# Macaron transformer layer: MoE feed-forward passes around a segmented memory attention pass

A Trainium2 kernel in raw Bass, and a series of changes to it. Each change is traced through the code, then its result is given.

`macaron` runs `ffn_pass` from the input to `x1`, `attention_pass` from `x1` to `x2`, and a second `ffn_pass` from `x2` to the output, each over all batches in turn. In each pass Sync loads `X` and stores `Y`, the Tensor engine writes the eight PSUM banks, Scalar and Vector empty them, and Pool sets constants and, in `ffn_pass`, splits the keys. `ffn_pass` overlaps the mixture-of-experts part of batch b with the attention part of batch b + 1 through `over_batches`. Explicit semaphores order the engines: most wait values are computed from the batch index, and the two `ffn_pass` calls share their semaphores, with `START = nth * B` carrying the counts on. For `Y`, `y_ready` counts the parts that Vector has finished and `y_stored` counts store DMAs at 16 each, plus 16 from a small Pool memset.

## The inputs

The reference program's inputs, by name, type and shape:

~~~text
L0_attn_x: float32 [8, 512, 256]
L0_attn_Wq: float32 [256, 512]
L0_attn_Wk: float32 [256, 512]
L0_attn_Wv: float32 [256, 512]
L0_attn_betas: float32 [1, 8, 1, 64]
L0_attn_Wo: float32 [512, 256]
L0_ffn_q_w: float32 [256, 256]
L0_ffn_q_b: float32 [256]
L0_ffn_k_w: float32 [256, 128]
L0_ffn_k_b: float32 [128]
L0_ffn_v_w: float32 [256, 128]
L0_ffn_v_b: float32 [128]
L0_ffn_o_w: float32 [256, 256]
L0_ffn_o_b: float32 [256]
L0_ffn_router_w: float32 [256, 8]
L0_ffn_router_b: float32 [8]
L0_ffn_w1: float32 [8, 256, 512]
L0_ffn_b1: float32 [8, 512]
L0_ffn_w2: float32 [8, 512, 256]
L0_ffn_b2: float32 [8, 256]
~~~

## The kernel

This version passes the check below. Parts that the changes do not touch are left out, as marked.

~~~python
from contextlib import ExitStack
import numpy as np
import concourse.bass as bass
from concourse import mybir
ALU = mybir.AluOpType
ACT = mybir.ActivationFunctionType
F32 = mybir.dt.float32
BF16 = mybir.dt.bfloat16
AX = mybir.AxisListType
P = 128
EPS = 1e-5
def wait(eng, sem, value):
    if not (isinstance(value, int) and value <= 0):
        eng.wait_ge(sem, value)
class Steps:
    def __init__(self, eng, sem, unit, per_unit):
        self.eng, self.sem, self.base, self.per_unit, self.n = eng, sem, unit * per_unit, per_unit, 0
    def own(self, instruction):
        instruction.then_inc(self.sem, 1)
        self.n += 1
        self.eng.wait_ge(self.sem, self.base + self.n)
    def end(self):
        assert self.n == self.per_unit, (self.n, self.per_unit)
def over_batches(eng, first, middle, last, start, n):
    first(start)
    with eng.Fori(start, start + n - 1) as b:
        middle(b)
    last(start + n - 1)
LN_STEPS = 7
# ... lines 30 to 48 left out
def ffn_pass(nc, new_sem, tag, nth, x_in, x_out, bank, ident, tri, w, scratch, dims):
    B, S, D, H, HD, KPH, E, F = dims
    T, DC, FC = S // P, D // P, F // P
    QUARTERS = 4
    HQ = H // QUARTERS
    PARTS = 3
    TERMS = [(0, 0), (1, 0), (2, 0), (0, 1), (1, 1), (0, 2)]
    K_MAX = 96
    K_EXP = K_MAX + PARTS
    PV_W = 32
    SC = H * T
    PER_Q = SC // QUARTERS
    NF = E * FC
    SCORE_SCALE = 1.0 / float(np.sqrt(KPH))
    OUT_SCALE = 0.5 * 0.3
    START = nth * B
    A_FRONT, A_SCM, A_POST = LN_STEPS + 3, 3 * QUARTERS, T + 14
    q_scr, k_scr, m_scr = scratch
    with ExitStack() as ctx:
        def sb(name, shape, dt=F32):
            return ctx.enter_context(nc.sbuf_tensor(f"{tag}_{name}", shape, dt))
        def sem(name):
            return new_sem(f"ffn_{name}")
        X = sb("x", [P, T, D])
        HS = sb("hs", [P, T, D])
        XR = sb("xr", [P, T, D])
        Y = sb("y", [P, T, D])
# ... lines 76 to 83 left out
        QS, KS = sb("QS", [K_EXP, H, S], BF16), sb("KS", [K_EXP, H, S], BF16)
        V = sb("V", [P, T, H, PV_W])
        M = sb("M", [P, T, H])
# ... lines 87 to 89 left out
        PT = sb("PT", [P, 8, S])
        PVS = sb("PVS", [P, QUARTERS, S])
        rec = sb("rec", [P, T, H])
        AO = sb("AO", [P, T, H * KPH])
        aoT = sb("aoT", [P, S])
        mlaT = sb("mlaT", [P, DC, S])
        L = sb("L", [P, T, E])
# ... lines 97 to 104 left out
        G = sb("G", [P, 2, S])
        OT = sb("OT", [P, DC, S])
        zero = sb("zero", [P, 1])
        x_loaded, xr_ready, y_ready, y_stored = sem("x_loaded"), sem("xr_ready"), sem("y_ready"), sem("y_stored")
        var_ready, sd_ready, hs_ready = sem("var_ready"), sem("sd_ready"), sem("hs_ready")
        hsT_filled, hsT_ready = sem("hsT_filled"), sem("hsT_ready")
# ... lines 111 to 125 left out
        h1_filled, gelu_ready, g_ready, g_used = sem("h1_filled"), sem("gelu_ready"), sem("g_ready"), sem("g_used")
        out_filled, ot_ready, nat_filled = sem("out_filled"), sem("ot_ready"), sem("nat_filled")
        dve_front, dve_scm, dve_post, pool_front = sem("dve_front"), sem("dve_scm"), sem("dve_post"), sem("pool_front")
        init = sem("init")
        INIT = 8 * (nth + 1)
        H1, C_BANK, OUT, SCM = bank[0:3], bank[3], bank[4:6], bank[6:8]
        SCE = [bank[2], bank[3], bank[6], bank[7]]
        PVB = bank[4:6]
        def scm_ring(a, n):
            return SCM[n % 2], a * QUARTERS * (PER_Q + 1) + n - 1
        block = ctx.enter_context(nc.Block())
        @block.sync
        def _(sp):
            def load(a):
                wait(sp, xr_ready, a)
                sp.dma_start(X[:, :, :], x_in[a - START].rearrange("(t p) d -> p t d", p=P)).then_inc(x_loaded, 16)
            def stacks(a):
                sp.wait_ge(q3_ready, a + 1)
                sp.dma_start(q_scr.rearrange("c r t -> r c t"), q3[:, :, :]).then_inc(split_stored, 16)
                sp.wait_ge(k3_ready, a + 1)
                sp.dma_start(k_scr.rearrange("c r t -> r c t"), k3[:, :, :]).then_inc(split_stored, 16)
                wait(sp, sce_filled, a * SC)
                sp.wait_ge(split_stored, a * 32 + 32)
                sp.wait_ge(init, INIT)
                for n, (i, j) in enumerate(TERMS):
                    at = slice(n * KPH, (n + 1) * KPH)
                    sp.dma_start(QS[at, :, :], q_scr[i].rearrange("(h k) t -> k h t", k=KPH)).then_inc(stacks_loaded, 16)
                    sp.dma_start(KS[at, :, :], k_scr[j].rearrange("(h k) t -> k h t", k=KPH)).then_inc(stacks_loaded, 16)
            def maxima(a):
                for q in range(QUARTERS):
                    sp.wait_ge(scm_drained, (a * QUARTERS + q + 1) * (PER_Q + 1))
                    sp.dma_start(m_scr[q], mT[:, :]).then_inc(m_stored, 16)
                    sp.wait_ge(m_stored, (a * QUARTERS + q) * 16 + 16)
                    sp.dma_start(QS[K_MAX:K_EXP, q * HQ:(q + 1) * HQ, :],
                                 m_scr[q].rearrange("(c h) t -> c h t", h=HQ)).then_inc(m_loaded[q], 16)
            def store(m):
                wait(sp, y_ready, 2 * m + 2)
                sp.dma_start(x_out[m - START].rearrange("(t p) d -> p t d", p=P), Y[:, :, :]).then_inc(y_stored, 16)
            def first(a):
                load(a)
                stacks(a)
                maxima(a)
            def middle(b):
                first(b + 1)
                store(b)
            over_batches(sp, first, middle, store, START, B)
            sp.wait_ge(y_stored, 16 * (START + B + 1))
            sp.wait_ge(m_stored, 16 * QUARTERS * (START + B))
            sp.wait_ge(split_stored, 32 * (START + B))
        @block.gpsimd
        def _(pool):
            pool.memset(QS[0:K_MAX, :, :], 0.0).then_inc(init, 1)
            pool.memset(KS[0:K_MAX, :, :], 0.0).then_inc(init, 1)
            pool.wait_ge(init, INIT - 6)
            pool.memset(KS[K_MAX:K_EXP, :, :], 1.0).then_inc(init, 1)
            pool.wait_ge(init, INIT - 5)
            pool.memset(V[:, :, :, :], 0.0).then_inc(init, 1)
            pool.memset(cT[:, :], 0.0).then_inc(init, 1)
            pool.memset(zero[:, :], 0.0).then_inc(init, 1)
            if nth == 0:
                pool.memset(Y[:, 0, 0:1], 0.0).then_inc(y_stored, 16)
            pool.wait_ge(init, INIT - 2)
            nothing = zero[:, :].to_broadcast([P, S])
            pool.memset(V[:, :, :, KPH:KPH + 1], 1.0).then_inc(init, 2)
            def split_k(a):
                s = Steps(pool, pool_front, a, 3)
                pool.wait_ge(k_ready, a + 1)
                wait(pool, split_stored, a * 32)
                s.own(pool.tensor_tensor(k3[:, 0, :], kf[:, :], nothing, ALU.add))
                s.own(pool.tensor_tensor(kres[:, :], kf[:, :], k3[:, 0, :], ALU.subtract))
                s.own(pool.tensor_tensor(k3[:, 1, :], kres[:, :], nothing, ALU.add))
                pool.tensor_tensor(k3[:, 2, :], kres[:, :], k3[:, 1, :], ALU.subtract).then_inc(k3_ready, 1)
                s.end()
            over_batches(pool, split_k, lambda b: split_k(b + 1), lambda m: None, START, B)
        @block.scalar
        def _(act):
            def front(a):
                act.wait_ge(var_ready, a + 1)
                act.activation(sd[:, :], ve[:, :], ACT.Sqrt).then_inc(sd_ready, 1)
                for c in range(DC):
                    act.wait_ge(hsT_filled, a * DC + c + 1)
                    act.activation(hsT[:, c, :], bank[c], ACT.Copy).then_inc(hsT_ready, 1)
                wait(act, q3_ready, a)
                act.wait_ge(q_filled, a + 1)
                act.activation(qf[:, :], bank[2][:, :], ACT.Identity, bias=w["q_bs"][:, 0:1],
                               scale=SCORE_SCALE).then_inc(q_ready, 1)
                wait(act, k3_ready, a)
                act.wait_ge(k_filled, a + 1)
                act.activation(kf[:, :], bank[3][:, :], ACT.Identity, bias=w["k_b"][:, 0:1]).then_inc(k_ready, 1)
            def moe(m):
                for e in range(E):
                    act.wait_ge(c_filled, m * E + e + 1)
                    wait(act, g_ready, m * NF + (e - 1) * FC) if e >= 2 else None
                    act.activation(Cb[:, e % 2, :], C_BANK[:, :], ACT.Copy).then_inc(cb_ready, 1)
                    for f in range(FC):
                        i = e * FC + f
                        act.wait_ge(h1_filled, m * NF + i + 1)
                        if i >= 2:
                            act.wait_ge(g_ready, m * NF + i - 1)
                        act.activation(Gt[:, i % 2, :], H1[i % 3][:, :], ACT.Gelu,
                                       bias=w["b1"][:, e, f:f + 1]).then_inc(gelu_ready, 1)
                act.wait_ge(out_filled, m + 1)
                for c in range(DC):
                    act.activation(OT[:, c, :], OUT[c][:, :], ACT.Copy).then_inc(ot_ready, 1)
            def exponentials(a):
                for i in range(SC):
                    act.wait_ge(sce_filled, a * SC + i + 1)
                    if i >= 8:
                        act.wait_ge(pv_used, a * SC + i - 7)
                    act.activation(PT[:, i % 8, :], SCE[i % 4][:, :], ACT.Exp).then_inc(probs_ready, 1)
            def post(a):
                act.wait_ge(aoT_filled, a + 1)
                act.activation(aoT[:, :], bank[4][:, :], ACT.Copy).then_inc(aoT_ready, 1)
                for c in range(DC):
                    act.wait_ge(mla_filled, a * DC + c + 1)
                    act.activation(mlaT[:, c, :], bank[6 + c][:, :], ACT.Identity,
                                   bias=w["o_b"][:, c:c + 1]).then_inc(mlaT_ready, 1)
                act.wait_ge(logits_ready, a + 1)
                act.activation(L[:, :, :], L[:, :, :], ACT.Exp).then_inc(ex_ready, 1)
                act.wait_ge(cT_filled, a + 1)
                act.activation(cT[0:E, :], bank[0][0:E, :], ACT.Copy).then_inc(cT_ready, 1)
            def first(a):
                front(a)
                exponentials(a)
                post(a)
            def middle(b):
                front(b + 1)
                moe(b)
                exponentials(b + 1)
                post(b + 1)
            act.wait_ge(init, INIT)
            over_batches(act, first, middle, moe, START, B)
        @block.vector
        def _(dve):
            def front(a):
# ... lines 261 to 263 left out
                dve.wait_ge(q_ready, a + 1)
                wait(dve, split_stored, a * 32)
                s.own(dve.tensor_copy(q3[:, 0, :], qf[:, :]))
                s.own(dve.tensor_tensor(qres[:, :], qf[:, :], q3[:, 0, :], ALU.subtract))
# ... lines 268 to 276 left out
            def maximum(a, q, j):
                n = q * (PER_Q + 1) + j
                scores, _ = scm_ring(a, n)
                dve.wait_ge(scm_filled, a * SC + q * PER_Q + j + 1)
                h, t = q * HQ + j // T, j % T
                dve.tensor_reduce(M[:, t, h:h + 1], scores[:, :], AX.X, ALU.max).then_inc(scm_drained, 1)
            def split_maxima(a, q, s):
                mq = M[:, :, q * HQ:(q + 1) * HQ]
                dve.wait_ge(scm_drained, a * QUARTERS * (PER_Q + 1) + q * (PER_Q + 1) + PER_Q)
                wait(dve, mT_filled, a * QUARTERS + q)
                s.own(dve.tensor_scalar(m3[:, :, 0, :], mq, -1.0, None, ALU.mult))
                s.own(dve.scalar_tensor_tensor(mres[:, :, :], mq, -1.0, m3[:, :, 0, :], ALU.mult, ALU.subtract))
                s.own(dve.tensor_copy(m3[:, :, 1, :], mres[:, :, :]))
                dve.tensor_tensor(m3[:, :, 2, :], mres[:, :, :], m3[:, :, 1, :], ALU.subtract).then_inc(m3_ready, 1)
            def evacuate_mT(a, q):
                n = q * (PER_Q + 1) + PER_Q
                scores, _ = scm_ring(a, n)
                dve.wait_ge(mT_filled, a * QUARTERS + q + 1)
                wait(dve, m_stored, (a * QUARTERS + q) * 16)
                dve.tensor_copy(mT[:, :], scores.bitcast(BF16)[0:PARTS * HQ, 0:S]).then_inc(scm_drained, 1)
            def quarter_step(a, q, j, s):
                if j < PER_Q:
                    maximum(a, q, j)
                else:
                    split_maxima(a, q, s)
                    evacuate_mT(a, q)
            def scale(m, i):
                if i % FC == 0:
                    dve.wait_ge(cb_ready, m * E + i // FC + 1)
                dve.wait_ge(gelu_ready, m * NF + i + 1)
                if i >= 2:
                    dve.wait_ge(g_used, m * NF + i - 1)
                dve.tensor_tensor(G[:, i % 2, :], Gt[:, i % 2, :], Cb[:, (i // FC) % 2, :],
                                  ALU.mult).then_inc(g_ready, 1)
            def moe(m, a):
                s = Steps(dve, dve_scm, a, A_SCM) if a is not None else None
                for i in range(NF):
                    scale(m, i)
                    if a is not None:
                        q, j = divmod(2 * i, PER_Q)
                        quarter_step(a, q, j, s)
                        quarter_step(a, q, j + 1, s)
                        if j + 2 == PER_Q:
                            quarter_step(a, q, PER_Q, s)
                if a is not None:
                    s.end()
                dve.wait_ge(y_stored, 16 * m + 16)
                dve.wait_ge(xr_ready, m + 1)
                for n in range(2):
                    dve.wait_ge(nat_filled, 2 * m + n + 1)
                    dve.scalar_tensor_tensor(Y[:, 2 * n:2 * n + 2, :].rearrange("p t d -> p (t d)"), bank[n][:, :],
                                             OUT_SCALE, XR[:, 2 * n:2 * n + 2, :].rearrange("p t d -> p (t d)"),
                                             ALU.mult, ALU.add).then_inc(y_ready, 1)
            def pv_out(a):
                for q in range(QUARTERS):
                    dve.wait_ge(pv_used, a * SC + (q + 1) * PER_Q)
                    dve.tensor_copy(PVS[:, q, :], PVB[q % 2][:, :]).then_inc(pvs_ready, 1)
            def post(a):
                s = Steps(dve, dve_post, a, A_POST)
                for t in range(T):
                    dve.wait_ge(pvT_filled, a * T + t + 1)
                    out = bank[t][:, :].rearrange("p (h c) -> p h c", c=PV_W)
                    s.own(dve.reciprocal(rec[:, t, :], out[:, :, KPH]))
                    dve.tensor_tensor(AO[:, t, :].rearrange("p (h k) -> p h k", k=KPH), out[:, :, 0:KPH],
                                      rec[:, t, :].unsqueeze(2).to_broadcast([P, H, KPH]),
                                      ALU.mult).then_inc(ao_ready, 1)
                dve.scalar_tensor_tensor(XR[:, :, :], HS[:, :, :], 0.5, X[:, :, :],
                                         ALU.mult, ALU.add).then_inc(xr_ready, 1)
                per_token = small[:, :].unsqueeze(2).to_broadcast([P, T, E])
                dve.wait_ge(router_filled, a + 1)
                s.own(dve.tensor_tensor(L[:, :, :], bank[5][:, 0:T * E].rearrange("p (t e) -> p t e", e=E),
                                        w["router_b"][:, :].unsqueeze(1).to_broadcast([P, T, E]), ALU.add))
                s.own(dve.tensor_reduce(small[:, :], L[:, :, :], AX.X, ALU.max))
                dve.tensor_tensor(L[:, :, :], L[:, :, :], per_token, ALU.subtract).then_inc(logits_ready, 1)
                dve.wait_ge(ex_ready, a + 1)
                s.own(dve.tensor_reduce(small[:, :], L[:, :, :], AX.X, ALU.add))
                s.own(dve.reciprocal(small[:, :], small[:, :]))
                s.own(dve.tensor_tensor(pr[:, :, :], L[:, :, :], per_token, ALU.mult))
                other = pr[:, :, :].unsqueeze(2).to_broadcast([P, T, E, E])
                this = pr[:, :, :].unsqueeze(3).to_broadcast([P, T, E, E])
                s.own(dve.tensor_tensor(gt[:, :, :, :], other, this, ALU.is_gt))
                s.own(dve.tensor_tensor(eq[:, :, :, :], other, this, ALU.is_equal))
                s.own(dve.tensor_tensor(eq[:, :, :, :], eq[:, :, :, :],
                                        tri[:, :, :].unsqueeze(1).to_broadcast([P, T, E, E]), ALU.mult))
                s.own(dve.tensor_tensor(gt[:, :, :, :], gt[:, :, :, :], eq[:, :, :, :], ALU.add))
                s.own(dve.tensor_reduce(rank[:, :, :], gt[:, :, :, :], AX.X, ALU.add))
                s.own(dve.scalar_tensor_tensor(comb[:, :, :], rank[:, :, :], 1.5, pr[:, :, :], ALU.is_lt, ALU.mult))
                s.own(dve.tensor_reduce(small[:, :], comb[:, :, :], AX.X, ALU.add))
                s.own(dve.tensor_scalar(small[:, :], small[:, :], 1e-8, None, ALU.add))
                s.own(dve.reciprocal(small[:, :], small[:, :]))
                dve.tensor_tensor(comb[:, :, :], comb[:, :, :], per_token, ALU.mult).then_inc(comb_ready, 1)
                s.end()
            def first(a):
                front(a)
                s = Steps(dve, dve_scm, a, A_SCM)
                for q in range(QUARTERS):
                    for j in range(PER_Q + 1):
                        quarter_step(a, q, j, s)
                s.end()
                pv_out(a)
                post(a)
            def middle(b):
                front(b + 1)
                moe(b, b + 1)
                pv_out(b + 1)
                post(b + 1)
            dve.wait_ge(init, INIT)
            over_batches(dve, first, middle, lambda m: moe(m, None), START, B)
        @block.tensor
        def _(pe):
# ... lines 387 to 425 left out
            def quarter_step(a, q, j):
                if j < PER_Q:
                    score_for_max(a, q, j)
                else:
                    turn_maxima(a, q)
# ... lines 431 to 433 left out
                def second(i):
                    e, f = divmod(i, FC)
                    pe.wait_ge(g_ready, m * NF + i + 1)
                    for c in range(DC):
                        last = pe.matmul(OUT[c][:, :], w["w2"][:, e, f, c * P:(c + 1) * P], G[:, i % 2, :],
                                         start=(i == 0), stop=False)
                    last.then_inc(g_used, 1)
# ... lines 441 to 473 left out
                def score(i):
                    q, j = divmod(i, PER_Q)
                    t, h = j // HQ, q * HQ + j % HQ
                    if j == 0:
                        pe.wait_ge(m_loaded[q], a * 16 + 16)
                    if i >= 4:
                        pe.wait_ge(probs_ready, a * SC + i - 3)
                    pe.matmul(SCE[i % 4][:, :], KS[0:K_EXP, h, t * P:(t + 1) * P], QS[0:K_EXP, h, :],
                              start=True, stop=True).then_inc(sce_filled, 1)
# ... lines 483 to 500 left out
            def post(a, m):
                pe.wait_ge(pvs_ready, (a + 1) * QUARTERS)
                if m is not None:
                    pe.wait_ge(y_ready, 2 * m + 2)
                for t in range(T):
                    for q in range(QUARTERS):
# ... lines 507 to 527 left out
            def first(a):
                front(a)
                for q in range(QUARTERS):
                    for j in range(PER_Q + 1):
                        quarter_step(a, q, j)
                exponentials(a)
                post(a, None)
            def middle(b):
                front(b + 1)
                moe(b, b + 1)
                exponentials(b + 1)
                post(b + 1, b)
            pe.wait_ge(init, INIT)
            over_batches(pe, first, middle, lambda m: moe(m, None), START, B)
def attention_pass(nc, new_sem, tag, x_in, x_out, bank, ident, ident_b, w, B, S, D, H, DK, LSEG):
    T, DC, NSEG, PAIRS = S // P, D // P, S // LSEG, H // 2
    HK = H * DK
    KC = HK // P
    VW = DK + 1
    SCALE = 1.0 / float(np.sqrt(DK))
    QK = 2 * PAIRS
    FRONT, PER_TILE = LN_STEPS, 9
    with ExitStack() as ctx:
        def sb(name, shape, dt=F32):
            return ctx.enter_context(nc.sbuf_tensor(f"{tag}_{name}", shape, dt))
        def sem(name):
            return new_sem(f"{tag}_{name}")
        X, HS, Y = sb("x", [P, T, D]), sb("hs", [P, T, D]), sb("y", [P, T, D])
        stats, mv = sb("stats", [P, T, 6]), sb("mv", [P, T, 2])
        ve, sd, rs = sb("ve", [P, T]), sb("sd", [P, T]), sb("rs", [P, T])
        carrier = sb("carrier", [P, 1])
        hsT = sb("hsT", [P, DC, S])
        qk = sb("qk", [P, QK, S])
        low = sb("low", [P, 2, S])
        ex = sb("ex", [P, 2, S])
        sqk = sb("sqk", [P, QK, S])
        sk = sb("sk", [P, T, HK])
        V = sb("V", [P, T, H, VW])
        MEM = sb("MEM", [P, NSEG, PAIRS, VW])
        SS = sb("SS", [P, 2, H, LSEG])
        mx, rr = sb("mx", [P, H]), sb("rr", [P, H])
        PB = sb("PB", [P, H, P])
        PBT = sb("PBT", [P, H, P])
        rz = sb("rz", [P, 2, PAIRS])
        AM = sb("AM", [P, HK])
        AL = sb("AL", [P, HK])
        AT = sb("AT", [P, HK])
        attT = sb("attT", [P, KC, P])
        x_loaded, y_ready, y_stored = sem("x_loaded"), sem("y_ready"), sem("y_stored")
        var_ready, sd_ready, hs_ready = sem("var_ready"), sem("sd_ready"), sem("hs_ready")
        hsT_filled, hsT_ready = sem("hsT_filled"), sem("hsT_ready")
        qk_filled, qk_ready, low_ready, ex_ready, sqk_ready = (
            sem("qk_filled"), sem("qk_ready"), sem("low_ready"), sem("ex_ready"), sem("sqk_ready"))
        v_filled, v_ready, sk_filled, sk_ready = sem("v_filled"), sem("v_ready"), sem("sk_filled"), sem("sk_ready")
        u_filled, mem_ready = sem("u_filled"), sem("mem_ready")
        s_filled, s_ready, e_ready, pb_ready = sem("s_filled"), sem("s_ready"), sem("e_ready"), sem("pb_ready")
        pbT_filled, pbT_ready = sem("pbT_filled"), sem("pbT_ready")
        l_filled, am_filled, at_ready = sem("l_filled"), sem("am_filled"), sem("at_ready")
        attT_filled, attT_ready, o_filled = sem("attT_filled"), sem("attT_ready"), sem("o_filled")
        dve_front, dve_tile = sem("dve_front"), sem("dve_tile")
        init = sem("init")
        INIT = 4
        RING = bank[2:6]
        block = ctx.enter_context(nc.Block())
        @block.sync
        def _(sp):
            with sp.Fori(0, B) as a:
                sp.dma_start(X[:, :, :], x_in[a].rearrange("(t p) d -> p t d", p=P)).then_inc(x_loaded, 16)
                wait(sp, y_ready, a * T + T)
                sp.dma_start(x_out[a].rearrange("(t p) d -> p t d", p=P), Y[:, :, :]).then_inc(y_stored, 16)
            sp.wait_ge(y_stored, 16 * (B + 1))
        @block.gpsimd
        def _(pool):
            pool.memset(PB[:, :, :], 0.0).then_inc(init, 1)
            pool.memset(Y[:, 0, 0:1], 0.0).then_inc(y_stored, 16)
            pool.memset(V[:, :, :, DK:VW], 1.0).then_inc(init, 1)
            pool.memset(MEM[:, 0, :, 0:DK], 0.0).then_inc(init, 1)
            pool.memset(MEM[:, 0, :, DK:VW], 1.0 / DK).then_inc(init, 1)
        @block.scalar
        def _(act):
            act.wait_ge(init, INIT)
            with act.Fori(0, B) as a:
                act.wait_ge(var_ready, a + 1)
                act.activation(sd[:, :], ve[:, :], ACT.Sqrt).then_inc(sd_ready, 1)
                for c in range(DC):
                    act.wait_ge(hsT_filled, a * DC + c + 1)
                    act.activation(hsT[:, c, :], bank[c], ACT.Copy).then_inc(hsT_ready, 1)
                for i in range(QK + 1):
                    if i < QK:
                        act.wait_ge(qk_filled, a * QK + i + 1)
                        act.activation(qk[:, i, :], RING[i % 4], ACT.Copy).then_inc(qk_ready, 1)
                    if i >= 1:
                        act.wait_ge(low_ready, a * QK + i)
                        if i >= 3:
                            act.wait_ge(sqk_ready, a * QK + i - 2)
                        act.activation(ex[:, (i - 1) % 2, :], low[:, (i - 1) % 2, :], ACT.Exp).then_inc(ex_ready, 1)
                for t in range(T):
                    act.wait_ge(v_filled, a * T + t + 1)
                    act.activation(V[:, t, :, 0:DK], RING[t].rearrange("p (h v) -> p h v", v=DK),
                                   ACT.Copy).then_inc(v_ready, 1)
                for t in range(T):
                    act.wait_ge(sk_filled, a * T + t + 1)
                    act.activation(sk[:, t, :], RING[t], ACT.Copy).then_inc(sk_ready, 1)
                for t in range(T):
                    act.wait_ge(s_ready, a * T + t + 1)
                    act.activation(SS[:, t % 2, :, :], SS[:, t % 2, :, :], ACT.Exp, scale=SCALE).then_inc(e_ready, 1)
                    act.wait_ge(pbT_filled, a * T + t + 1)
                    for n in range(2):
                        act.activation(PBT[:, n * PAIRS:(n + 1) * PAIRS, :].rearrange("p h i -> p (h i)"),
                                       bank[2 + n], ACT.Copy).then_inc(pbT_ready, 1)
                    act.wait_ge(attT_filled, a * T + t + 1)
                    act.activation(attT[:, :, :].rearrange("p c i -> p (c i)"), bank[5], ACT.Copy).then_inc(attT_ready, 1)
        @block.vector
        def _(dve):
            dve.wait_ge(init, INIT)
            with dve.Fori(0, B) as a:
                s = Steps(dve, dve_front, a, FRONT)
                dve.wait_ge(x_loaded, a * 16 + 16)
                layernorm(dve, s, X, HS, stats, mv, ve, sd, rs, T, var_ready, sd_ready, hs_ready, a, carrier[:, :])
                s.end()
                for i in range(QK + 1):
# ... lines 649 to 659 left out
                    if n >= 1:
                        dve.wait_ge(mem_ready, a * (NSEG - 1) + n)
                    dve.tensor_tensor(MEM[:, n + 1, :, :], MEM[:, n, :, :],
                                      bank[2 + n % 2][:, 0:PAIRS * VW].rearrange("p (h v) -> p h v", v=VW),
                                      ALU.add).then_inc(mem_ready, 1)
                s = Steps(dve, dve_tile, a, PER_TILE * T)
                for t in range(T):
                    dve.wait_ge(s_filled, a * T + t + 1)
                    if t >= 1:
                        dve.wait_ge(pbT_filled, a * T + t)
                    for n in range(2):
                        sc = bank[6 + n][:, 0:PAIRS * LSEG].rearrange("p (h j) -> p h j", j=LSEG)
                        last = dve.tensor_reduce(mx[:, n * PAIRS:(n + 1) * PAIRS], sc, AX.X, ALU.max)
                    s.own(last)
                    for n in range(2):
                        sc = bank[6 + n][:, 0:PAIRS * LSEG].rearrange("p (h j) -> p h j", j=LSEG)
                        last = dve.tensor_tensor(SS[:, t % 2, n * PAIRS:(n + 1) * PAIRS, :], sc,
                                                 mx[:, n * PAIRS:(n + 1) * PAIRS].unsqueeze(2).to_broadcast([P, PAIRS, LSEG]),
                                                 ALU.subtract)
                    last.then_inc(s_ready, 1)
                    dve.wait_ge(e_ready, a * T + t + 1)
                    s.own(dve.tensor_reduce(rr[:, :], SS[:, t % 2, :, :], AX.X, ALU.add))
                    s.own(dve.reciprocal(rr[:, :], rr[:, :]))
                    for n in range(2):
                        half = slice(n * LSEG, (n + 1) * LSEG)
                        last = dve.tensor_tensor(PB[half, :, half], SS[half, t % 2, :, :],
                                                 rr[half, :].unsqueeze(2).to_broadcast([LSEG, H, LSEG]), ALU.mult)
                    last.then_inc(pb_ready, 1)
                    dve.wait_ge(am_filled, a * T + t + 1)
                    by_head = AM[:, :].rearrange("p (c two v) -> p two c v", two=2, v=DK)
                    for n in range(2):
                        am = bank[n][:, 0:PAIRS * VW].rearrange("p (c v) -> p c v", v=VW)
                        last = dve.reciprocal(rz[:, n, :], am[:, :, DK])
                    s.own(last)
                    for n in range(2):
                        am = bank[n][:, 0:PAIRS * VW].rearrange("p (c v) -> p c v", v=VW)
                        last = dve.tensor_tensor(by_head[:, n, :, :], am[:, :, 0:DK],
                                                 rz[:, n, :].unsqueeze(2).to_broadcast([P, PAIRS, DK]), ALU.mult)
                    s.own(last)
                    s.own(dve.tensor_tensor(AM[:, :], AM[:, :], w["gate"][:, :], ALU.mult))
                    dve.wait_ge(l_filled, a * T + t + 1)
                    s.own(dve.tensor_tensor(AL[:, :], bank[4], w["omg"][:, :], ALU.mult))
                    if t >= 1:
                        dve.wait_ge(attT_filled, a * T + t)
                    dve.tensor_tensor(AT[:, :], AM[:, :], AL[:, :], ALU.add).then_inc(at_ready, 1)
                    if t == 0:
                        dve.wait_ge(y_stored, a * 16 + 16)
                    dve.wait_ge(o_filled, a * T + t + 1)
                    s.own(dve.tensor_copy(Y[:, t, :], bank[5][:, 0:D]))
                    s.own(dve.memset(rz[:, :, 0:1], 0.0))
                    dve.tensor_tensor(Y[:, t, :], Y[:, t, :], X[:, t, :], ALU.add).then_inc(y_ready, 1)
                s.end()
        @block.tensor
        def _(pe):
            def carry(free):
                pe.matmul(free[:, 510:512], ident_b[:, :], ident_b[:, 0:2], start=True, stop=True)
            pe.wait_ge(init, INIT)
            with pe.Fori(0, B) as a:
                pe.wait_ge(hs_ready, a + 1)
                for c in range(DC):
                    for t in range(T):
                        last = pe.transpose(bank[c][:, t * P:(t + 1) * P], HS[:, t, c * P:(c + 1) * P], ident[:, :])
                    last.then_inc(hsT_filled, 1)
                pe.wait_ge(hsT_ready, (a + 1) * DC)
                for i in range(QK):
                    weight = w["la_q"] if i < PAIRS else w["la_k"]
                    pair = i % PAIRS
                    if i >= 4:
                        pe.wait_ge(qk_ready, a * QK + i - 3)
                    for c in range(DC):
                        last = pe.matmul(RING[i % 4], weight[:, c, pair * P:(pair + 1) * P], hsT[:, c, :],
                                         start=(c == 0), stop=(c == DC - 1))
                    last.then_inc(qk_filled, 1)
                for t in range(T):
                    pe.wait_ge(qk_ready, a * QK + QK - 4 + t + 1)
                    for c in range(DC):
                        last = pe.matmul(RING[t], hsT[:, c, t * P:(t + 1) * P], w["la_v"][:, c, :],
                                         start=(c == 0), stop=(c == DC - 1))
                    last.then_inc(v_filled, 1)
                pe.wait_ge(sqk_ready, (a + 1) * QK)
                for t in range(T):
                    pe.wait_ge(v_ready, a * T + t + 1)
                    for pair in range(PAIRS):
                        last = pe.transpose(RING[t][:, pair * P:(pair + 1) * P],
                                            sqk[:, PAIRS + pair, t * P:(t + 1) * P], ident[:, :])
                    last.then_inc(sk_filled, 1)
                pe.wait_ge(sk_ready, (a + 1) * T)
                carry(bank[2])
                for n in range(NSEG - 1):
                    t, rows = n // 2, slice((n % 2) * LSEG, (n % 2 + 1) * LSEG)
                    if n >= 2:
                        pe.wait_ge(mem_ready, a * (NSEG - 1) + n - 1)
                        carry(bank[2 + n % 2])
# ... lines 753 to 759 left out
                for t in range(T):
# ... lines 761 to 797 left out
                    last.then_inc(o_filled, 1)
                    pe.wait_ge(y_ready, a * T + t + 1)
def macaron(nc, x, Wq, Wk, Wv, betas, Wo, q_w, q_b, k_w, k_b, v_w, v_b, o_w, o_b,
            router_w, router_b, w1, b1, w2, b2, out):
    B, S, D = x.shape
    E, _, F = w1.shape
    H = 16
    LAT = k_w.shape[1]
    KPH, HD = LAT // H, D // H
    AH, ADK = betas.shape[1], betas.shape[3]
    LSEG = 64
    DC, FC = D // P, F // P
    assert LAT == P and AH * ADK == Wq.shape[1]
    with ExitStack() as ctx:
        def sb(name, shape, dt=F32):
            return ctx.enter_context(nc.sbuf_tensor(name, shape, dt))
        semaphores = {}
        def sem(name):
            if name not in semaphores:
                semaphores[name] = ctx.enter_context(nc.semaphore(name))
            return semaphores[name]
        bank = [ctx.enter_context(nc.psum_tensor(f"bank{i}", [P, 512], F32))[:, :] for i in range(8)]
# ... lines 820 to 830 left out
        x1 = nc.dram_tensor("x1", (B, S, D), F32, kind="Internal").ap()
        x2 = nc.dram_tensor("x2", (B, S, D), F32, kind="Internal").ap()
        scratch = [nc.dram_tensor(n, s, BF16, kind="Internal").ap() for n, s in
# ... lines 834 to 836 left out
        def load_and_make():
            with ExitStack() as inner:
                q_full = inner.enter_context(nc.sbuf_tensor("q_full", [P, DC, D], F32))
                ones = inner.enter_context(nc.sbuf_tensor("ones", [P, E, E], F32))
# ... lines 841 to 854 left out
                QB = 16 * (len(plain) + H + 1)
                @block.sync
                def _(sp):
                    sp.dma_start(q_full[:, :, :], q_w.rearrange("(c p) n -> p c n", p=P)).then_inc(q_full_loaded, 16)
                    for h in range(H):
                        sp.dma_start(w["q_bs"][h * KPH:(h + 1) * KPH, :],
                                     q_b[h * HD:h * HD + KPH].rearrange("(p one) -> p one", one=1)).then_inc(loaded, 16)
                    for to, source in plain:
                        sp.dma_start(to, source).then_inc(loaded, 16)
                    sp.wait_ge(zeroed, 3)
                    sp.dma_start(w["b2"][0:E, :], b2).then_inc(loaded, 16)
                @block.gpsimd
                def _(pool):
                    pool.memset(w["b2"][:, :], 0.0).then_inc(zeroed, 1)
                    pool.memset(ident[:, :], 0.0).then_inc(zeroed, 1)
                    pool.memset(ones[:, :, :], 1.0).then_inc(zeroed, 1)
                    pool.wait_ge(zeroed, 3)
                    pool.affine_select(out=ident[:, :], in_=ident[:, :], compare_op=ALU.not_equal, fill=1.0,
                                       base=0, pattern=[[-1, P]], channel_multiplier=1).then_inc(diag, 1)
                    pool.affine_select(out=tri[:, :, :], in_=ones[:, :, :], compare_op=ALU.is_gt, fill=0.0,
                                       base=0, pattern=[[1, E], [-1, E]], channel_multiplier=0).then_inc(diag, 1)
                @block.vector
                def _(dve):
                    dve.wait_ge(diag, 2)
                    dve.tensor_copy(w["ident_b"][:, :], ident[:, :]).then_inc(made, 1)
                    for e in range(E):
                        dve.tensor_copy(w["sel"][:, e, :], ident[:, e:e + 1].to_broadcast([P, P])).then_inc(made, 1)
                    dve.wait_ge(q_full_loaded, 16)
                    for c in range(DC):
                        dve.tensor_copy(w["q_w"][:, c, :].rearrange("p (h k) -> p h k", k=KPH),
                                        q_full[:, c, :].rearrange("p (h x) -> p h x", x=HD)[:, :, 0:KPH]).then_inc(made, 1)
                    dve.wait_ge(loaded, QB)
                    dve.tensor_scalar(w["q_bs"][:, :], w["q_bs"][:, :], 1.0 / float(np.sqrt(KPH)), None,
                                      ALU.mult).then_inc(made, 1)
                    dve.wait_ge(made, 1 + E + DC + 1)
# ... lines 890 to 892 left out
        with ExitStack() as inner:
            HK = AH * ADK
            KC = HK // P
            la = {"la_q": [P, DC, HK], "la_k": [P, DC, HK], "la_v": [P, DC, HK], "la_o": [P, KC, D],
                  "gate": [P, HK], "omg": [P, HK]}
            la = {k: inner.enter_context(nc.sbuf_tensor(k, s, F32)) for k, s in la.items()}
# ... lines 899 to 902 left out
                def _(sp):
                    for k, source in (("la_q", Wq), ("la_k", Wk), ("la_v", Wv), ("la_o", Wo)):
                        sp.dma_start(la[k][:, :, :], source.rearrange("(c p) n -> p c n", p=P)).then_inc(la_loaded, 16)
                    sp.dma_start(la["gate"][:, :], betas.rearrange("a h b v -> (a h b v)").partition_broadcast(P)) \
                      .then_inc(la_loaded, 16)
                @block.scalar
                def _(act):
                    act.wait_ge(la_loaded, 80)
                    act.activation(la["gate"][:, :], la["gate"][:, :], ACT.Exp, scale=-1.0).then_inc(exp_ready, 1)
                @block.vector
                def _(dve):
                    dve.wait_ge(exp_ready, 1)
                    dve.tensor_scalar(la["gate"][:, :], la["gate"][:, :], 1.0, None, ALU.add).then_inc(gate_step, 1)
                    dve.wait_ge(gate_step, 1)
                    dve.reciprocal(la["gate"][:, :], la["gate"][:, :]).then_inc(gate_step, 1)
                    dve.wait_ge(gate_step, 2)
                    dve.tensor_scalar(la["omg"][:, :], la["gate"][:, :], -1.0, 1.0, ALU.mult, ALU.add).then_inc(gate_step, 1)
                    dve.wait_ge(gate_step, 3)
            attention_pass(nc, sem, "la", x1, x2, bank, ident, w["ident_b"], la, B, S, D, AH, ADK, LSEG)
        ffn_pass(nc, sem, "f2", 1, x2, out, bank, ident, tri, w, scratch, dims)
_INS = ["L0_attn_x", "L0_attn_Wq", "L0_attn_Wk", "L0_attn_Wv", "L0_attn_betas", "L0_attn_Wo",
# ... lines 924 to 926 left out
def kernel(**inputs):
# ... lines 928 to 931 left out
    for name in _INS:
# ... lines 933 to 939 left out
        args.append(nc.dram_tensor(f"in_{name}", a.shape, mybir.dt.from_np(a.dtype), kind="ExternalInput").ap())
    shape = inputs["L0_attn_x"].shape
    out = nc.dram_tensor("out", shape, F32, kind="ExternalOutput").ap()
# ... lines 943 to 946 left out
~~~

## The check

Each version is built for the chip and then run in the instruction-level simulator with its race detector on. The run must end, and the outputs must be finite and agree with the reference within bounds. A version can fail by a data race (a PSUM bank conflict among them), a semaphore race, a deadlock, NaN or inf, wrong values, a read of memory that it has not written, or a refusal by the build. The simulator fills memory that was never written with NaN and refuses most reads of bytes that still belong to an earlier tile.

## Change 1, to the kernel above

This one passes the check and is taken as given; some later changes start from it.

~~~diff
--- before.py
+++ after.py
@@ -592,6 +592,7 @@
         @block.sync
         def _(sp):
             with sp.Fori(0, B) as a:
+                wait(sp, y_ready, a * T)
                 sp.dma_start(X[:, :, :], x_in[a].rearrange("(t p) d -> p t d", p=P)).then_inc(x_loaded, 16)
                 wait(sp, y_ready, a * T + T)
                 sp.dma_start(x_out[a].rearrange("(t p) d -> p t d", p=P), Y[:, :, :]).then_inc(y_stored, 16)
~~~

## Change 2, on top of change 1

~~~diff
--- before.py
+++ after.py
@@ -596,11 +596,10 @@
                 sp.dma_start(X[:, :, :], x_in[a].rearrange("(t p) d -> p t d", p=P)).then_inc(x_loaded, 16)
                 wait(sp, y_ready, a * T + T)
                 sp.dma_start(x_out[a].rearrange("(t p) d -> p t d", p=P), Y[:, :, :]).then_inc(y_stored, 16)
-            sp.wait_ge(y_stored, 16 * (B + 1))
+            sp.wait_ge(y_stored, 16 * B)
         @block.gpsimd
         def _(pool):
             pool.memset(PB[:, :, :], 0.0).then_inc(init, 1)
-            pool.memset(Y[:, 0, 0:1], 0.0).then_inc(y_stored, 16)
             pool.memset(V[:, :, :, DK:VW], 1.0).then_inc(init, 1)
             pool.memset(MEM[:, 0, :, 0:DK], 0.0).then_inc(init, 1)
             pool.memset(MEM[:, 0, :, DK:VW], 1.0 / DK).then_inc(init, 1)
@@ -704,7 +703,7 @@
                         dve.wait_ge(attT_filled, a * T + t)
                     dve.tensor_tensor(AT[:, :], AM[:, :], AL[:, :], ALU.add).then_inc(at_ready, 1)
                     if t == 0:
-                        dve.wait_ge(y_stored, a * 16 + 16)
+                        dve.wait_ge(y_stored, a * 16)
                     dve.wait_ge(o_filled, a * T + t + 1)
                     s.own(dve.tensor_copy(Y[:, t, :], bank[5][:, 0:D]))
                     s.own(dve.memset(rz[:, :, 0:1], 0.0))
~~~

The change removes the Pool memset of `Y` that increments `y_stored` in `attention_pass`, and lowers that pass's Vector wait and final Sync wait on `y_stored` by 16. Two things are to be checked: whether the Sync engine's wait for `16 * B` covers every store into `x_out`, and whether the Vector wait for `a * 16` puts each `tensor_copy` into `Y` after the preceding store.

Sync issues one store per iteration, B in all, each with `.then_inc(y_stored, 16)`. The semaphore's name carries the pass's own tag through `new_sem(f"{tag}_{name}")`, so the stores of `ffn_pass` do not enter it. With the memset gone, B stores make `16 * B`, exactly what the final wait asks for. The Trainium skill (DMA: Bandwidth & Descriptors) states that the full 16 of a DMA means all of its data has landed, so the wait covers every store.

Store a waits for `y_ready` at `a * T + T`, which needs the Vector writes of batch a. When Vector stands at t = 0 of batch a, only stores 0 to a - 1 have been issued, and they total `a * 16`. The wait therefore needs all of them complete, and the later `tensor_copy` writes follow it in the Vector program. Batch 0 asks for 0 and has no earlier store. The circle stays open, since store a - 1 needs only the writes of batch a - 1. Each `tensor_copy` fills a whole `Y[:, t, :]`, and the one at t = 0 covers the column that the memset set.

Verdict: it passes the check.

Result: the version passed the check.

## Change 3, on top of change 1

~~~diff
--- before.py
+++ after.py
@@ -169,7 +169,7 @@
                 first(b + 1)
                 store(b)
             over_batches(sp, first, middle, store, START, B)
-            sp.wait_ge(y_stored, 16 * (START + B + 1))
+            sp.wait_ge(y_stored, 16 * (START + B))
             sp.wait_ge(m_stored, 16 * QUARTERS * (START + B))
             sp.wait_ge(split_stored, 32 * (START + B))
         @block.gpsimd
@@ -320,7 +320,7 @@
                             quarter_step(a, q, PER_Q, s)
                 if a is not None:
                     s.end()
-                dve.wait_ge(y_stored, 16 * m + 16)
+                wait(dve, y_stored, 16 * m)
                 dve.wait_ge(xr_ready, m + 1)
                 for n in range(2):
                     dve.wait_ge(nat_filled, 2 * m + n + 1)
@@ -596,7 +596,7 @@
                 sp.dma_start(X[:, :, :], x_in[a].rearrange("(t p) d -> p t d", p=P)).then_inc(x_loaded, 16)
                 wait(sp, y_ready, a * T + T)
                 sp.dma_start(x_out[a].rearrange("(t p) d -> p t d", p=P), Y[:, :, :]).then_inc(y_stored, 16)
-            sp.wait_ge(y_stored, 16 * (B + 1))
+            sp.wait_ge(y_stored, 16 * B)
         @block.gpsimd
         def _(pool):
             pool.memset(PB[:, :, :], 0.0).then_inc(init, 1)
~~~

The change lowers by 16 the Vector wait on `y_stored` in `moe` and the final Sync waits on `y_stored` in `ffn_pass` and `attention_pass`. Two things are to be checked: whether each write of `Y` in `moe` follows the end of the preceding batch's store, and whether the final Sync waits cover the last store into `x_out` in each pass.

In the first `ffn_pass` the Pool line `pool.memset(Y[:, 0, 0:1], 0.0).then_inc(y_stored, 16)` still runs, and each `store(m)` adds another 16. Take the last batch, m = B - 1, which runs as `moe(m, None)`. Its wait is for `16 * (B - 1)`. The memset gives 16 and stores 0 to B - 3 give `16 * (B - 2)`, which together meet it. Store B - 2 is left out of the count. Nothing later on the Sync queue can stand in for it, because after that store Sync issues only store B - 1, which waits for `y_ready` at `2 * B`. So the first `scalar_tensor_tensor` may overwrite `Y[:, 0:2, :]` while store B - 2 is still reading `Y`, and wrong values can reach `x1`.

The final Sync waits are short in the same way: `16 * (START + B)` and `16 * B` are met by the memset and all stores but the last. In the first `ffn_pass` that line comes after the last store, which itself needs the unordered writes of `Y`, and the other passes come later, so the race on `Y` is met first.

Verdict: it fails with a data race.

Result: the version failed with a data race.

~~~text
RaceCondition: Single-core race (core 0)
WRITE(f1_y) without proper synchronization with prior op READ(f1_y) that updates ffn_y_stored to 128, but this WRITE only waited on ffn_y_stored >= 112. The prior op is SDMA packets on HWDGE queue of SP (qSPDynamicHW) engines 0,1,2,3,4,5,6,7,8,9,10,11,12,13,14,15 (#219 on engine 0).
Prior Instruction I-261 :  SP DMACopy out=[dt.float32@x1_set:R[SP_tmp_259][[256, 128], [32768, 4], [1, 256]], R64[SP_bcreg1_lo:SP_bcreg1_hi]] in=[dt.float32@f1_y_set:[[1024, 128], [256, 4], [1, 256]], R64[SP_bcreg1_lo:SP_bcreg1_hi]] queue=qSPDynamicHW mode=Copy oob_is_err=True cce_op=AluOpType.bypass single_packet=False ant_dge_precooked=True  update:S[ffn_y_stored]+=16
[cut]
~~~

## Change 4, to the kernel above

~~~diff
--- before.py
+++ after.py
@@ -703,7 +703,7 @@
                         dve.wait_ge(attT_filled, a * T + t)
                     dve.tensor_tensor(AT[:, :], AM[:, :], AL[:, :], ALU.add).then_inc(at_ready, 1)
                     if t == 0:
-                        dve.wait_ge(y_stored, a * 16 + 16)
+                        dve.wait_ge(y_stored, a * 16)
                     dve.wait_ge(o_filled, a * T + t + 1)
                     s.own(dve.tensor_copy(Y[:, t, :], bank[5][:, 0:D]))
                     s.own(dve.memset(rz[:, :, 0:1], 0.0))
~~~

The change lowers the Vector wait on `y_stored` in `attention_pass` from `a * 16 + 16` to `a * 16`. Two things are to be checked: whether the Pool memset of `Y[:, 0, 0:1]` is ordered before the first `tensor_copy` into `Y`, and whether the store of the preceding batch has finished reading `Y` when the Vector engine writes it for the next batch.

At a = 0 the new wait asks for 0 and holds nothing back. Vector has by then passed `dve.wait_ge(init, INIT)` with INIT = 4, fed by the memsets of `PB`, `V` and twice `MEM`, three of which follow the `Y` memset on Pool. The Trainium skill (GPSIMD Engine Reference) states that a core starts the next instruction after its share of the one before, and that completion needs all eight cores. So `init` at 4 means that the `Y` memset is done.

For a above 0, the memset and stores 0 to a - 2 make `a * 16`, so store a - 1 is not counted. Vector opens batch a with `dve.wait_ge(x_loaded, a * 16 + 16)`, and Sync issues load a after store a - 1 on one queue. Both move 128 partitions, hence use all 16 DMA engines. The Trainium skill (DMA: Bandwidth & Descriptors) states that when a later descriptor of an engine's queue completes, an earlier one has finished reading. Store a - 1 has then read all of `Y`. The final wait for `16 * (B + 1)` still counts every store.

Verdict: it passes the check.

Result: the version passed the check.
